# Start-up reordering: first row loads, edge decoding, parameter-column transpose and the first square-root activation

A Trainium2 kernel in raw Bass, reviewed for correctness before it was run.

## The reference

~~~python
import numpy as np
import jax
import jax.numpy as jnp
def _softmax(x, axis=-1):
    return jax.nn.softmax(x, axis=axis)
def _gelu(x):
    return jax.nn.gelu(x, approximate=True)
def _silu(x):
    return jax.nn.silu(x)
def _sigmoid(x):
    return jax.nn.sigmoid(x)
def _layernorm(x, axis=-1, eps=1e-05):
    m = jnp.mean(x, axis=axis, keepdims=True)
    v = jnp.var(x, axis=axis, keepdims=True)
    return (x - m) / jnp.sqrt(v + eps)
def _scatter_add(tgt, idx, src, axis=0):
    return tgt.at[idx].add(src)
def _segment_sum(src, seg, n):
    return jax.ops.segment_sum(src, seg, n)
kernel_name = 'mk_gps_d1_gnn_r8_a7daae'
def setup_inputs(seed: int=0):
    np.random.seed(seed)
    _w = jnp.asarray
    def _rec_inputs():
        import jax
        import jax.numpy as jnp
        _gk = jax.random.key(seed)
        x = -0.0001126 + 1 * jax.random.normal(jax.random.fold_in(_gk, 1), (1250, 768), jnp.float32)
        src = jax.random.randint(jax.random.fold_in(_gk, 2), (20000,), 0, 1250, jnp.int32)
        dst = jax.random.randint(jax.random.fold_in(_gk, 3), (20000,), 0, 1250, jnp.int32)
        _o = jnp.argsort(dst, stable=True)
        src = src[_o]
        dst = dst[_o]
        return (x, src, dst)
    x, src, dst = _rec_inputs()
    def _L0_gnn_setup():
        import jax, jax.numpy as jnp
        import numpy as np
        N = 1250
        E = 20000
        D = 768
        H1, C1 = (4, 192)
        H2, C2 = (2, 96)
        EPS = 1e-05
        NEG_SLOPE = 0.2
        def layer_norm(x, g, b):
            mu = x.mean(-1, keepdims=True)
            var = ((x - mu) ** 2).mean(-1, keepdims=True)
            return (x - mu) * jax.lax.rsqrt(var + EPS) * g + b
        def gat_conv(x, src, dst, W, a_src, a_dst, bias, H, C, n):
            h = (x @ W).reshape(n, H, C)
            s_src = (h * a_src).sum(-1)
            s_dst = (h * a_dst).sum(-1)
            e = jax.nn.leaky_relu(s_src[src] + s_dst[dst], NEG_SLOPE)
            emax = jax.ops.segment_max(e, dst, num_segments=n)
            ee = jnp.exp(e - emax[dst])
            denom = jax.ops.segment_sum(ee, dst, num_segments=n)
            alpha = ee / denom[dst]
            out = jax.ops.segment_sum(alpha[:, :, None] * h[src], dst, num_segments=n)
            return out.reshape(n, H * C) + bias
        key = jax.random.key(seed)
        ks = jax.random.split(key, 16)
        sd = 1.0 / np.sqrt(D)
        inp = {'x': jax.random.normal(ks[0], (N, D), jnp.float32), 'edge_index': jax.random.randint(ks[1], (2, E), 0, N, jnp.int64), 'norm_g': jnp.ones((D,), jnp.float32), 'norm_b': jnp.zeros((D,), jnp.float32), 'W1': jax.random.normal(ks[2], (D, H1 * C1), jnp.float32) * sd, 'a_src1': jax.random.normal(ks[3], (H1, C1), jnp.float32) * sd, 'a_dst1': jax.random.normal(ks[4], (H1, C1), jnp.float32) * sd, 'b1': jnp.zeros((H1 * C1,), jnp.float32), 'W2': jax.random.normal(ks[5], (H1 * C1, H2 * C2), jnp.float32) * sd, 'a_src2': jax.random.normal(ks[6], (H2, C2), jnp.float32) * sd, 'a_dst2': jax.random.normal(ks[7], (H2, C2), jnp.float32) * sd, 'b2': jnp.zeros((H2 * C2,), jnp.float32), 'Wu': jax.random.normal(ks[8], (D + H2 * C2, D), jnp.float32) / np.sqrt(D + H2 * C2), 'bu': jnp.zeros((D,), jnp.float32)}
        return inp
    _L0_gnn_all = _L0_gnn_setup()
    _L0_gnn_in = {k: v for k, v in _L0_gnn_all.items() if k in ('norm_g', 'norm_b', 'W1', 'a_src1', 'a_dst1', 'b1', 'W2', 'a_src2', 'a_dst2', 'b2', 'Wu', 'bu')}
    del _L0_gnn_all
    def _L0_mix_setup():
        import jax, jax.numpy as jnp
        import numpy as np
        NUM_HEADS = 12
        def _reference_tuple_inner(x, w_qkv, w_proj, b_proj):
            B, S, E = x.shape
            H = NUM_HEADS
            D = E // H
            qkv = (x @ w_qkv).reshape(B, S, 3, H, D).transpose(2, 0, 3, 1, 4)
            q, k, v = (qkv[0], qkv[1], qkv[2])
            q = jax.nn.elu(q) + 1.0
            k = jax.nn.elu(k) + 1.0
            kv = jnp.einsum('bhsd,bhse->bhde', k, v)
            k_sum = jnp.sum(k, axis=-2)
            z = 1.0 / jnp.einsum('bhsd,bhd->bhs', q, k_sum)
            out = jnp.einsum('bhsd,bhde->bhse', q, kv) * z[..., None]
            out = out.transpose(0, 2, 1, 3).reshape(B, S, E)
            out = out @ w_proj + b_proj
            return (out, kv)
        key = jax.random.key(seed)
        k1, k2, k3 = jax.random.split(key, 3)
        B, S, E = (8, 512, 768)
        x = jax.random.normal(k1, (B, S, E), dtype=jnp.float32)
        w_qkv = jax.random.normal(k2, (E, 3 * E), dtype=jnp.float32) * 0.02
        w_proj = jax.random.normal(k3, (E, E), dtype=jnp.float32) * 0.02
        b_proj = jnp.zeros((E,), dtype=jnp.float32)
        return {'x': x, 'w_qkv': w_qkv, 'w_proj': w_proj, 'b_proj': b_proj}
    _L0_mix_all = _L0_mix_setup()
    _L0_mix_in = {k: v for k, v in _L0_mix_all.items() if k in ('w_qkv', 'w_proj', 'b_proj')}
    del _L0_mix_all
    def _L0_ffn_setup():
        import jax, jax.numpy as jnp
        import numpy as np
        B, S, D = (4, 1024, 768)
        E = 8
        H = 768
        HS = 384
        TOPK_ROUTED = 2
        key = jax.random.key(seed)
        ks = jax.random.split(key, 10)
        w = lambda k, shape: jax.random.normal(k, shape, dtype=jnp.float32) * 0.02
        return {'x': jax.random.normal(ks[0], (B, S, D), dtype=jnp.float32), 'router_w': w(ks[1], (D, E)), 'w_gate': w(ks[2], (E, D, H)), 'w_up': w(ks[3], (E, D, H)), 'w_down': w(ks[4], (E, H, D)), 'ws_gate': w(ks[5], (D, HS)), 'ws_up': w(ks[6], (D, HS)), 'ws_down': w(ks[7], (HS, D)), 'sg_w': w(ks[8], (D, 1)), 'sg_b': jnp.zeros((1,), jnp.float32)}
    _L0_ffn_all = _L0_ffn_setup()
    _L0_ffn_in = {k: v for k, v in _L0_ffn_all.items() if k in ('router_w', 'w_gate', 'w_up', 'w_down', 'ws_gate', 'ws_up', 'ws_down', 'sg_w', 'sg_b')}
    del _L0_ffn_all
    return {'x': x, 'src': src, 'dst': dst, 'L0_gnn_norm_g': _L0_gnn_in['norm_g'], 'L0_gnn_norm_b': _L0_gnn_in['norm_b'], 'L0_gnn_W1': _L0_gnn_in['W1'], 'L0_gnn_a_src1': _L0_gnn_in['a_src1'], 'L0_gnn_a_dst1': _L0_gnn_in['a_dst1'], 'L0_gnn_b1': _L0_gnn_in['b1'], 'L0_gnn_W2': _L0_gnn_in['W2'], 'L0_gnn_a_src2': _L0_gnn_in['a_src2'], 'L0_gnn_a_dst2': _L0_gnn_in['a_dst2'], 'L0_gnn_b2': _L0_gnn_in['b2'], 'L0_gnn_Wu': _L0_gnn_in['Wu'], 'L0_gnn_bu': _L0_gnn_in['bu'], 'L0_mix_w_qkv': _L0_mix_in['w_qkv'], 'L0_mix_w_proj': _L0_mix_in['w_proj'], 'L0_mix_b_proj': _L0_mix_in['b_proj'], 'L0_ffn_router_w': _L0_ffn_in['router_w'], 'L0_ffn_w_gate': _L0_ffn_in['w_gate'], 'L0_ffn_w_up': _L0_ffn_in['w_up'], 'L0_ffn_w_down': _L0_ffn_in['w_down'], 'L0_ffn_ws_gate': _L0_ffn_in['ws_gate'], 'L0_ffn_ws_up': _L0_ffn_in['ws_up'], 'L0_ffn_ws_down': _L0_ffn_in['ws_down'], 'L0_ffn_sg_w': _L0_ffn_in['sg_w'], 'L0_ffn_sg_b': _L0_ffn_in['sg_b']}
def reference(x, src, dst, L0_gnn_norm_g, L0_gnn_norm_b, L0_gnn_W1, L0_gnn_a_src1, L0_gnn_a_dst1, L0_gnn_b1, L0_gnn_W2, L0_gnn_a_src2, L0_gnn_a_dst2, L0_gnn_b2, L0_gnn_Wu, L0_gnn_bu, L0_mix_w_qkv, L0_mix_w_proj, L0_mix_b_proj, L0_ffn_router_w, L0_ffn_w_gate, L0_ffn_w_up, L0_ffn_w_down, L0_ffn_ws_gate, L0_ffn_ws_up, L0_ffn_ws_down, L0_ffn_sg_w, L0_ffn_sg_b):
    import jax
    import jax.numpy as jnp
    def _L0_gnn_ref(x, edge_index, norm_g, norm_b, W1, a_src1, a_dst1, b1, W2, a_src2, a_dst2, b2, Wu, bu):
        import jax, jax.numpy as jnp
        import numpy as np
        N = 1250
        E = 20000
        D = 768
        H1, C1 = (4, 192)
        H2, C2 = (2, 96)
        EPS = 1e-05
        NEG_SLOPE = 0.2
        def layer_norm(x, g, b):
            mu = x.mean(-1, keepdims=True)
            var = ((x - mu) ** 2).mean(-1, keepdims=True)
            return (x - mu) * jax.lax.rsqrt(var + EPS) * g + b
        def gat_conv(x, src, dst, W, a_src, a_dst, bias, H, C, n):
            h = (x @ W).reshape(n, H, C)
            s_src = (h * a_src).sum(-1)
            s_dst = (h * a_dst).sum(-1)
            e = jax.nn.leaky_relu(s_src[src] + s_dst[dst], NEG_SLOPE)
            emax = jax.ops.segment_max(e, dst, num_segments=n)
            ee = jnp.exp(e - emax[dst])
            denom = jax.ops.segment_sum(ee, dst, num_segments=n)
            alpha = ee / denom[dst]
            out = jax.ops.segment_sum(alpha[:, :, None] * h[src], dst, num_segments=n)
            return out.reshape(n, H * C) + bias
        loops = jnp.arange(N, dtype=edge_index.dtype)
        src = jnp.concatenate([edge_index[0], loops])
        dst = jnp.concatenate([edge_index[1], loops])
        x_norm = layer_norm(x, norm_g, norm_b)
        out1 = gat_conv(x_norm, src, dst, W1, a_src1, a_dst1, b1, H1, C1, N)
        out2 = gat_conv(out1, src, dst, W2, a_src2, a_dst2, b2, H2, C2, N)
        combined = jnp.concatenate([x, out2], axis=-1)
        return combined @ Wu + bu
    def _L0_mix_ref(x, w_qkv, w_proj, b_proj):
        import jax, jax.numpy as jnp
        import numpy as np
        NUM_HEADS = 12
        def _reference_tuple_inner(x, w_qkv, w_proj, b_proj):
            B, S, E = x.shape
            H = NUM_HEADS
            D = E // H
            qkv = (x @ w_qkv).reshape(B, S, 3, H, D).transpose(2, 0, 3, 1, 4)
            q, k, v = (qkv[0], qkv[1], qkv[2])
            q = jax.nn.elu(q) + 1.0
            k = jax.nn.elu(k) + 1.0
            kv = jnp.einsum('bhsd,bhse->bhde', k, v)
            k_sum = jnp.sum(k, axis=-2)
            z = 1.0 / jnp.einsum('bhsd,bhd->bhs', q, k_sum)
            out = jnp.einsum('bhsd,bhde->bhse', q, kv) * z[..., None]
            out = out.transpose(0, 2, 1, 3).reshape(B, S, E)
            out = out @ w_proj + b_proj
            return (out, kv)
        return _reference_tuple_inner(x, w_qkv, w_proj, b_proj)[0]
    def _L0_ffn_ref(x, router_w, w_gate, w_up, w_down, ws_gate, ws_up, ws_down, sg_w, sg_b):
        import jax, jax.numpy as jnp
        import numpy as np
        B, S, D = (4, 1024, 768)
        E = 8
        H = 768
        HS = 384
        TOPK_ROUTED = 2
        probs = jax.nn.softmax(x @ router_w, axis=-1)
        gates, idx = jax.lax.top_k(probs, TOPK_ROUTED)
        gates = gates / jnp.sum(gates, axis=-1, keepdims=True)
        n_exp = router_w.shape[1]
        dense_g = jnp.sum(jax.nn.one_hot(idx, n_exp, dtype=x.dtype) * gates[..., None], axis=-2)
        g = jax.nn.silu(jnp.einsum('bsd,edh->bseh', x, w_gate))
        u = jnp.einsum('bsd,edh->bseh', x, w_up)
        expert_out = jnp.einsum('bseh,ehd->bsed', g * u, w_down)
        routed = jnp.einsum('bse,bsed->bsd', dense_g, expert_out)
        shared = jax.nn.silu(x @ ws_gate) * (x @ ws_up) @ ws_down
        alpha = jax.nn.sigmoid(x @ sg_w + sg_b)
        return alpha * shared + (1.0 - alpha) * routed
    edge_index = jnp.stack([src, dst])
    xn = _layernorm(x, axis=-1)
    x = x + _L0_gnn_ref(xn, edge_index, L0_gnn_norm_g, L0_gnn_norm_b, L0_gnn_W1, L0_gnn_a_src1, L0_gnn_a_dst1, L0_gnn_b1, L0_gnn_W2, L0_gnn_a_src2, L0_gnn_a_dst2, L0_gnn_b2, L0_gnn_Wu, L0_gnn_bu) + _L0_mix_ref(xn[None], L0_mix_w_qkv, L0_mix_w_proj, L0_mix_b_proj)[0]
    x = x + _L0_ffn_ref(_layernorm(x, axis=-1)[None], L0_ffn_router_w, L0_ffn_w_gate, L0_ffn_w_up, L0_ffn_w_down, L0_ffn_ws_gate, L0_ffn_ws_up, L0_ffn_ws_down, L0_ffn_sg_w, L0_ffn_sg_b)[0]
    return x
_drawn_inputs = setup_inputs
def setup_inputs(seed=0):
    import zlib
    import numpy as np
    out = dict(_drawn_inputs(seed))
    spreads = {'L0_gnn_norm_g': (1.0, 0.6),
     'L0_gnn_norm_b': (0.0, 0.1),
     'L0_gnn_b1': (0.0, 0.1),
     'L0_gnn_b2': (0.0, 0.1),
     'L0_gnn_bu': (0.0, 0.1),
     'L0_mix_b_proj': (0.0, 0.1)}
    factors = {'L0_gnn_a_src1': 4.553,
     'L0_gnn_a_dst1': 8.0,
     'L0_gnn_a_src2': 8.0,
     'L0_gnn_a_dst2': 8.0,
     'L0_mix_w_qkv': 8.0,
     'L0_mix_w_proj': 8.0,
     'L0_ffn_sg_w': 6.052}
    for name, (base, spread) in spreads.items():
        noise = np.random.default_rng([zlib.crc32(name.encode()), seed]).standard_normal(out[name].shape)
        drawn = base * np.exp(spread * noise) if base else spread * noise
        out[name] = jnp.asarray(drawn.astype(out[name].dtype))
    for name, factor in factors.items():
        out[name] = (out[name] * factor).astype(out[name].dtype)
    return out
~~~

## The kernel before

This version passed the check below.

Parts that the change does not touch are left out, as marked.

~~~python
from contextlib import ExitStack
import concourse.bass as bass
from concourse import mybir
F32 = mybir.dt.float32
BF16 = mybir.dt.bfloat16
F16 = mybir.dt.float16
I32 = mybir.dt.int32
U32 = mybir.dt.uint32
U16 = mybir.dt.uint16
ALU = mybir.AluOpType
ACT = mybir.ActivationFunctionType
AX = mybir.AxisListType
P = 128
EPS = 1e-5
SLOPE = 0.2
MASKED = -1.0e30
ARENA = 52900
SMALL = 3456
class Chain:
    def __init__(self, eng, sem):
        self.eng, self.sem, self.n = eng, sem, 0
    def __call__(self, ins):
# ... lines 23 to 28 left out
def gps_layer(nc, x, src, dst, norm_g, norm_b, W1, a_src1, a_dst1, b1, W2, a_src2, a_dst2, b2, Wu, bu,
              w_qkv, w_proj, b_proj, router_w, w_gate, w_up, w_down, ws_gate, ws_up, ws_down, sg_w, sg_b,
              out):
    N, D = x.shape
    KD = D // P
    NT = 10
    T = N // NT
    E = src.shape[0]
    EC = E // T
    H1, C1 = a_src1.shape
    H2, C2 = a_src2.shape
    NQ = D // C2
    VW = H2 * (C2 + 1) + 2 * H2
    DG = 3
    G = -(-N // DG)
    GW = -(-G // 4) * 4
    NBK = NT * DG
    CW = DG * G
    NCH = (E + NBK * (P - 1)) // P
    NCH += NCH % 2
    NE = router_w.shape[1]
    HS = ws_gate.shape[1]
    HP = P // 2
    NTM = -(-((2 * N + NE * (HP - 1)) // HP) // 2)
    assert T * NT == N and T * EC == E and T <= P and G <= 512 and NTM % 2 == 1
    assert C1 == 2 * C2 and H1 * C1 == D and NCH == 186
    with ExitStack() as ctx:
        def sem(name):
            return ctx.enter_context(nc.semaphore(name))
        arena = ctx.enter_context(nc.sbuf_tensor("arena", [P, ARENA], F32))
        ps = [ctx.enter_context(nc.psum_tensor(f"bank{i}", [P, 512], F32)) for i in range(8)]
# ... lines 60 to 113 left out
        def scratch(name, shape, dt):
            return nc.dram_tensor(name, shape, dt, kind="Internal").ap()
# ... lines 116 to 121 left out
        XA = 2 * NT
        KL = 3
        LN_GROUPS = [(0, 2), (2, 4), (4, NT)]
        KORDER = [(t, hf) for hf in range(2) for t in range(KL)] + [(t, hf) for t in range(KL, NT) for hf in range(2)]
# ... lines 126 to 128 left out
        XS, KBUF = 20246, 15472
        take = region(COUNTS, MASK - COUNTS)
        BPART = 10
# ... lines 132 to 164 left out
        RC = 16
        RJ = EC // RC
        RE = NT - 4
        assert RE + 4 == RJ
        TC = 8
        NTB = 10
        NSC = EC - NTB * TC
# ... lines 172 to 184 left out
        QN = 2 * T
        NG = NT // 2
# ... lines 187 to 192 left out
        OB = 6
# ... lines 194 to 209 left out
        NPT = 3
# ... lines 211 to 218 left out
        FW = 192
        NF = NT * D // FW
        wchunk = take(2 * KD * FW).rearrange("p (b k n) -> p b k n", b=2, k=KD)
        NX = 5
# ... lines 223 to 230 left out
        HG = HS + NE + 1
        KS = HS // P
# ... lines 233 to 241 left out
        WBO = END - 3 * KD * D
# ... lines 243 to 248 left out
        EWW = KD * D
        EW = [(SMALL + WBO + i * EWW, SMALL + w) for i, w in enumerate((0, EWW, V12 + NT * D + KD * N + KD * HG - EWW))]
        assert NT * D <= 2 * EWW <= NT * D + KD * HS and 6 * D <= KD * N + KD * HG - EWW
        SPARE = [SMALL + 2 * EWW, SMALL + 3 * EWW, SMALL + 2 * EWW]
# ... lines 253 to 287 left out
        NO = 4
# ... lines 289 to 413 left out
        ROWSETS = [("s", 0, H1)] + [("ab", H1 + H2 + 2 * n, 2) for n in range(H1)] + [("s", H1, H2)] \
            + [("ab", H1 + H2 + 2 * n, 2) for n in range(H1, H1 + H2)]
        AB = [1, 2, 3, 4, 6, 7]
        S2 = 5
        PIECES = [(0, 4), (4, 4), (8, 2)]
# ... lines 419 to 427 left out
        SIDE_END = 2
        AHEAD = 6
# ... lines 430 to 441 left out
        CHUNKS = [1, 2, 3, 0, 0, 1, 2, 3]
        NB = NF
# ... lines 444 to 605 left out
        def ffn_pe(pe, xf_turn):
# ... lines 607 to 693 left out
            def tile(j, b):
# ... lines 695 to 705 left out
                else:
                    pe.wait_ge(s_last, 1)
                    tp.transpose(ps[6][:, 0:P], rows_f.to_broadcast([P, P]), ident).then_inc(s_slot_xT, 1)
                h_transposes(j, b, 1)
                pe.wait_ge(s_ew[2], loads)
# ... lines 711 to 726 left out
        def ffn_act(act):
            def take_xf(t):
                act.wait_ge(s_xt, 2 * (NT + t) + 1)
                sc.activation(xfT[:, 0:3, t * T:(t + 1) * T], ps[4][:, 0:3 * T].rearrange("p (k n) -> p k n", k=3),
                              ACT.Copy).then_inc(s_xta, 1)
            act.wait_ge(s_stats, 5)
            sc.activation(std[0:T, 0:5], mv[0:T, 0:5, 1], ACT.Sqrt, bias=epst[0:T]).then_inc(s_std, 1)
            for t in range(3):
                take_xf(t)
            act.wait_ge(s_stats, 6)
            sc.activation(std[0:T, 5:NT], mv[0:T, 5:NT, 1], ACT.Sqrt, bias=epst[0:T]).then_inc(s_std, 1)
            for t in range(NT):
                if t + 3 < NT:
# ... lines 740 to 747 left out
            for t in range(NT):
                act.wait_ge(s_shT, t + 1)
                if t >= 2:
                    act.wait_ge(s_sdn, 2 * (t - 1))
                sc.activation(sg_hT[:, t % 2].rearrange("p k n -> p (k n)"), ps[4 + t % 2][:, 0:KS * T], ACT.Copy).then_inc(s_shTs, 1)
            def load_x(j, b):
                act.dma_start(xgb[:, b], xg_dram[bass.ds(j * P, P)]).then_inc(s_xg[b], 16)
            def take_x(j, b):
                for i in range(2):
                    act.wait_ge(s_slot_xT, 2 * j + 1 + i)
                    sc.activation(xgT[:, b, 3 * i:3 * i + 3].rearrange("p k n -> p (k n)"), ps[6 + i][:, 0:384],
                                  ACT.Copy).then_inc(s_xTs, 1)
            def tile(j, b):
                last = isinstance(j, int) and j == NTM - 1
# ... lines 762 to 766 left out
                act.wait_ge(s_ht, 2 * j + 1)
                sc.activation(hT[:, b, 0:3].rearrange("p k n -> p (k n)"), ps[0][:, 0:384], ACT.Copy).then_inc(s_hTa, 1)
                if not last:
                    take_x(j + 1, 1 - b)
                else:
                    act.wait_ge(s_h, 2 * j)
                    act.wait_ge(s_y, j + 2)
                    sc.activation(gs[:, 1, 0:384], ps[4][:, 0:384], ACT.Copy).then_inc(s_last, 1)
            act.wait_ge(s_rows, 16 * 2 * NT)
            load_x(0, 0)
# ... lines 777 to 779 left out
        def ffn_dve(dve, step, add_out, mean_var):
# ... lines 781 to 868 left out
            dve.wait_ge(s_starts, 3)
            dv.tensor_scalar(estart[0:1], ps[6][0:1, 8:8 + NE], float(HP), None, ALU.mult).then_inc(s_startrow, 1)
            step(dv.tensor_copy(chs[0:T], ps[6][0:T, 9:9 + NE]))
            shared_h(0)
# ... lines 873 to 948 left out
            def list_changes():
# ... lines 950 to 954 left out
                for v in range(5):
                    what = (cht, che)[v] if v < 2 else chc
                    if v >= 2:
                        to = EW[v - 2]
                        step(dv.tensor_scalar(chc[0:1], isr[0:1], float(to[1] - to[0]), float(to[0]), ALU.mult, ALU.add))
                        step.wait()
                        step(stt(out=chc[0:1], in0=chu[0:1], scalar=float(SPARE[v - 2] - to[0]), in1=chc[0:1],
                                 op0=ALU.mult, op1=ALU.add))
                    step.wait()
# ... lines 964 to 1011 left out
            def add_rows(j, h):
# ... lines 1013 to 1015 left out
                for o in range(2):
                    cols = accb[0:HP, h, o * 384:(o + 1) * 384]
                    stt(out=cols, in0=ps[4 + o][HP * h:HP * h + HP, 0:384], scalar=slot_info[0:HP, j, h, 0:1], in1=cols,
                        op0=ALU.mult, op1=ALU.add).then_inc(s_yd, 1)
            def last_rows():
# ... lines 1021 to 1026 left out
                for o in range(2):
                    dve.wait_ge(s_last, 5 + o)
                    cols = accb[:, 0, o * 384:(o + 1) * 384]
                    dv.tensor_tensor(cols, cols, ps[7 - o][:, 0:384], ALU.add).then_inc(s_yd, 1)
            for j in range(NTM - 1):
                take_h(j)
                take_hT(j)
                if j == 0:
                    dve.wait_ge(s_infoin, 32)
                    dv.tensor_copy(rows_f, info_last[:, 1:2].bitcast(I32)).then_inc(s_last, 1)
                    dve.wait_ge(s_last, 1)
                add_rows(j, 0)
                add_rows(j, 1)
            take_h(NTM - 1)
            take_hT(NTM - 1)
            last_rows()
        @block.sync
        def _(sp):
            sp.dma_start(ei[0:T, 0:EC], src.rearrange("(p c) -> p c", p=T)).then_inc(s_edges, 16)
            sp.dma_start(ei[0:T, EC:2 * EC], dst.rearrange("(p c) -> p c", p=T)).then_inc(s_edges, 16)
            def rows_in(g):
                rows_dma(sp, xs[0:T, 2 * g:2 * g + 2], x_rows[:, 2 * g:2 * g + 2], s_x[g])
            def key_weights(hf, done):
                sp.dma_start(wkv[:, 0, :, hf * 384:(hf + 1) * 384],
                             w_qkv[:, D + hf * 384:D + (hf + 1) * 384].rearrange("(k p) n -> p k n", p=P)).then_inc(done, 16)
            rows_in(0)
            key_weights(0, s_wb[0])
            rows_in(1)
            key_weights(1, s_wk1)
            for g in range(2, 5):
                rows_in(g)
            sp.dma_start(wkv[:, 1], w_qkv[:, 2 * D:3 * D].rearrange("(k p) n -> p k n", p=P)).then_inc(s_wb[1], 16)
            sp.wait_ge(s_const, 9)
            sp.dma_start(table_dram.rearrange("(p c) o -> p (c o)", p=P), zeros[:, 0:NCH]).then_inc(s_zero, 16)
            for j in range(NTM):
                sp.dma_start(xg_dram[j * P:(j + 1) * P], zeros).then_inc(s_zero, 16)
            sp.wait_ge(s_xta, XA)
            sp.dma_start(w1[:, :, :], W1.rearrange("(k p) n -> p k n", p=P)).then_inc(s_w1, 16)
            for h in range(H2):
                sp.dma_start(w2x[0:C2, :, h * (C2 + 1):h * (C2 + 1) + C2],
                             W2[:, h * C2:(h + 1) * C2].rearrange("(q p) n -> p q n", p=C2)).then_inc(s_w1, 16)
            sp.dma_start(a2bc[0:C2, 0:2 * C2], a_src2.rearrange("h c -> (h c)").partition_broadcast(C2)).then_inc(s_w1, 16)
            sp.dma_start(a2bc[0:C2, 2 * C2:4 * C2], a_dst2.rearrange("h c -> (h c)").partition_broadcast(C2)).then_inc(s_w1, 16)
            sp.dma_start(xnT_dram, xnT.rearrange("p k n -> p (k n)")).then_inc(s_spill, 16)
            sp.wait_ge(s_scat, 16 * NSC)
# ... lines 1072 to 1126 left out
        def _(pool):
            step = Chain(pool, s_pool)
            pl.memset(rowsin, 0.0).then_inc(s_rowz, 1)
            step(pl.memset(ident, 0.0))
            pl.memset(ones_b, 1.0).then_inc(s_const, 1)
            pl.memset(epst, EPS).then_inc(s_const, 1)
            step(pl.iota(iota_i, pattern=[[1, GW]], base=0, channel_multiplier=0))
            step(pl.memset(tri, 1.0))
            step(pl.memset(triinc, 1.0))
            step(pl.memset(notlower, -1.0))
            step.wait()
            pl.affine_select(out=ident, in_=ident, compare_op=ALU.not_equal, fill=1.0, base=0,
                             pattern=[[-1, P]], channel_multiplier=1).then_inc(s_const, 1)
            pl.tensor_copy(iota, iota_i[:, 0:G]).then_inc(s_const, 1)
            pl.tensor_copy(iota_h, iota_i).then_inc(s_const, 1)
            pl.affine_select(out=tri, in_=tri, compare_op=ALU.is_ge, fill=0.0, base=-1,
                             pattern=[[1, P]], channel_multiplier=-1).then_inc(s_const, 1)
            pl.affine_select(out=triinc, in_=triinc, compare_op=ALU.is_ge, fill=0.0, base=0,
                             pattern=[[1, P]], channel_multiplier=-1).then_inc(s_const, 1)
            pl.affine_select(out=notlower, in_=notlower, compare_op=ALU.is_ge, fill=0.0, base=0,
                             pattern=[[-1, P]], channel_multiplier=1).then_inc(s_const, 1)
            pl.memset(zeros, 0.0).then_inc(s_const, 1)
            pool.wait_ge(s_const, 9)
            step(pl.memset(runmask, 1.0))
            step.wait()
# ... lines 1152 to 1155 left out
                .then_inc(s_padout, 16)
            pool.wait_ge(s_zero, 16 * (NTM + 1))
            pool.wait_ge(s_tabin, 1)
            for c in range(NSC):
                pl.indirect_dma_start(table_dram[:, :], bass.IndirectOffsetOnAxis(ap=slot_i[0:T, c:c + 1], axis=0),
                                      vhw[0:T, NTB * TC + c:NTB * TC + c + 1], None).then_inc(s_scat, 16)
            def source_onehot(j):
                if j >= 2 * OB:
                    pool.wait_ge(s_cps, j - 2 * OB + 1)
                pl.tensor_scalar(ohs[:, (j // OB) % 2, j % OB], iota_h[:, 0:T], srow[:, j:j + 1], None, ALU.is_equal)\
                    .then_inc(s_ohs, 1)
            pool.wait_ge(s_tabin, 3)
            for j in range(NCH):
                source_onehot(j)
            ffn_pool(pool)
        @block.tensor
        def _(pe):
            pe.wait_ge(s_const, 9)
            pe.wait_ge(s_cin, 96)
            tp.transpose(ps[7][:, 0:38], rowsin[0:38, :], ident[0:38, 0:38]).then_inc(s_colps, 1)
            def turn_x(t):
                pe.wait_ge(s_xn, t + 1)
                for hf in range(2):
                    if t:
                        pe.wait_ge(s_xta, 2 * (t - 1) + hf + 1)
                    for i in range(3):
                        k = 3 * hf + i
                        ins = tp.transpose(ps[2 + hf][:, i * T:(i + 1) * T], xs[0:T, t, k * P:(k + 1) * P], ident[0:T, 0:T])
                    ins.then_inc(s_xt, 1)
            def edge_counts():
                pe.wait_ge(s_oh, 5)
                pe.wait_ge(s_upto, NBK // BPART)
                tp.matmul(ps[6][0:NBK, 0:1], upto[0:T, :, EC - 1], ones_b[0:T, 0:1], start=True, stop=True).then_inc(s_cnt, 1)
            def edge_starts():
                pe.wait_ge(s_chunks, 1)
                pe.wait_ge(s_cols, 1)
                tp.matmul(ps[7][0:1, 0:NBK], chb.bitcast(BF16)[0:NBK, 0:1], tri[0:NBK, 0:NBK], start=True, stop=True)
                tp.matmul(ps[7][0:NBK, 32:33], triinc[0:NBK, 0:NBK], chb.bitcast(BF16)[0:NBK, 0:1],
# ... lines 1194 to 1230 left out
                for pr in range(KD):
                    ins = tp.matmul(ps[4 + pr // 3][:, (pr % 3) * 129:(pr % 3) * 129 + 129],
                                    kbuf[t % 4][0:T, pr * P:(pr + 1) * P], vbuf[0:T, t % 2, pr, :],
                                    start=(t == 0 and pr % 3 == 0), stop=(t == NT - 1 and pr % 3 == 2),
                                    skip_group_check=True)
                ins.then_inc(s_kvused, 1)
            def key_product(t, hf):
                i = key_at(t, hf)
                pe.wait_ge(s_xta, 2 * t + 2)
                pe.wait_ge(s_wb[0] if hf == 0 else s_wk1, 16)
                if i >= 2:
                    pe.wait_ge(s_kexp, i - 1)
                for k in range(KD):
                    ins = tp.matmul(ps[i % 2][0:T, 0:384], xnT[:, k, t * T:(t + 1) * T],
                                    wkv[:, 0, k, hf * 384:(hf + 1) * 384], start=(k == 0), stop=(k == KD - 1))
                ins.then_inc(s_kps, 1)
            turn_x(0)
            turn_x(1)
            key_product(0, 0)
            key_product(1, 0)
            turn_x(2)
            turn_x(3)
            key_product(2, 0)
            key_product(0, 1)
            edge_counts()
            key_product(1, 1)
            edge_starts()
            key_product(2, 1)
            for t in range(4, NT):
                turn_x(t)
                edge_rank(t - 4)
            pe.wait_ge(s_xta, XA)
            g = 2
            for t in range(NT):
                for hf in range(2):
                    if t == 0:
                        pe.wait_ge(s_wb[1], 16)
# ... lines 1268 to 1295 left out
            def w1_turn(h, i):
# ... lines 1297 to 1303 left out
                for b in range(3):
                    ins = tp.transpose(ps[i % 2][0:C2, b * P:(b + 1) * P], w1[:, 3 * (i % 2) + b, c:c + C2], ident)
                ins.then_inc(s_w1t, 1)
            def w12_product(h, kp):
# ... lines 1308 to 1370 left out
            def turn_rows(i, col):
# ... lines 1372 to 1379 left out
                turned[0] = i + 1
                tp.transpose(ps[5][0:ROWSETS[i][2] * NT, 0:T], col, ident[0:T, 0:T]).then_inc(s_rowps, 1)
            def turn_mix(t):
                pe.wait_ge(s_mixn, 2 * t + 2)
# ... lines 1384 to 1480 left out
            def turn_out(h, i):
# ... lines 1482 to 1486 left out
                for d in range(m):
                    ins = tp.transpose(ps[bank][0:C2, d * T:(d + 1) * T], out2[0:T, a + d, h, :], ident[0:T, 0:T])
                ins.then_inc(s_o2p, 1)
            def sides2(h, st):
# ... lines 1491 to 1517 left out
            def xf_turn(t):
                pe.wait_ge(s_xf, t + 1)
                for hf in range(2):
                    if t:
                        pe.wait_ge((s_xta, s_xtd)[hf], (XA, 0)[hf] + t)
                    for i in range(3):
                        k = 3 * hf + i
                        ins = tp.transpose(ps[4 + hf][:, i * T:(i + 1) * T], xf[0:T, t, k * P:(k + 1) * P], ident[0:T, 0:T])
                    ins.then_inc(s_xt, 1)
            for t in range(7):
                gnn_out(t)
            for t in range(3):
                xf_turn(t)
                gnn_out(7 + t)
            ffn_pe(pe, xf_turn)
        @block.scalar
        def _(act):
            act.wait_ge(s_rowz, 1)
            act.dma_start(rowsin[0:6], norm_g.rearrange("(k p) -> k p", p=P)).then_inc(s_cin, 16)
            act.dma_start(rowsin[6:12], norm_b.rearrange("(k p) -> k p", p=P)).then_inc(s_cin, 16)
            act.dma_start(rowsin[12:20, 0:C2], b1.rearrange("(k p) -> k p", p=C2)).then_inc(s_cin, 16)
            act.dma_start(rowsin[20:28, 0:C2], a_src1.rearrange("h (f p) -> (h f) p", p=C2)).then_inc(s_cin, 16)
            act.dma_start(rowsin[28:36, 0:C2], a_dst1.rearrange("h (f p) -> (h f) p", p=C2)).then_inc(s_cin, 16)
            act.dma_start(rowsin[36:38, 0:C2], b2.rearrange("(k p) -> k p", p=C2)).then_inc(s_cin, 16)
            act.wait_ge(s_const, 9)
            act.wait_ge(s_colps, 1)
            sc.activation(cols, ps[7][:, 0:38], ACT.Copy).then_inc(s_cols, 1)
            def ln_std(n):
                lo, hi = LN_GROUPS[n]
                act.wait_ge(s_stats, n + 1)
                sc.activation(std[0:T, lo:hi], mv[0:T, lo:hi, 1], ACT.Sqrt, bias=epst[0:T]).then_inc(s_std, 1)
            def take_x(t):
                for hf in range(2):
                    act.wait_ge(s_xt, 2 * t + hf + 1)
                    sc.activation(xnT[:, 3 * hf:3 * hf + 3, t * T:(t + 1) * T],
                                  ps[2 + hf][:, 0:3 * T].rearrange("p (k n) -> p k n", k=3), ACT.Copy).then_inc(s_xta, 1)
            def key_exp(t, hf):
                i = key_at(t, hf)
                act.wait_ge(s_kps, i + 1)
                if i >= 2:
                    act.wait_ge(s_kfeat, i - 1)
                sc.activation(kexp[0:T, i % 2], ps[i % 2][0:T, 0:384], ACT.Exp)
                sc.activation(krelu[0:T, i % 2], ps[i % 2][0:T, 0:384], ACT.Relu).then_inc(s_kexp, 1)
            ln_std(0)
            take_x(0)
            take_x(1)
            ln_std(1)
            key_exp(0, 0)
            key_exp(1, 0)
            take_x(2)
            take_x(3)
            key_exp(2, 0)
            key_exp(0, 1)
            ln_std(2)
            key_exp(1, 1)
            key_exp(2, 1)
            for t in range(4, NT):
                take_x(t)
            act.wait_ge(s_stats, 4)
            sc.activation(std2[0:T], var2[0:T], ACT.Sqrt, bias=epst[0:T]).then_inc(s_std, 1)
            for t in range(NT):
                if t == 2:
                    act.wait_ge(s_rankfree, RJ)
                    act.wait_ge(s_starts, 2)
                    sc.activation(words(SMALL + COUNTS, CW16)[0:T], zeros[0:T, 0:1].to_broadcast([T, CW16]), ACT.Copy).then_inc(s_cz, 1)
                for hf in range(2):
                    act.wait_ge(s_vps, 2 * t + hf + 1)
                    if t >= 2:
                        act.wait_ge(s_kvused, t - 1)
                    sc.activation(vbuf[0:T, t % 2, 3 * hf:3 * hf + 3, 0:P], ps[2 + hf][0:T, 0:384].rearrange("p (k n) -> p k n", k=3),
                                  ACT.Copy).then_inc(s_vsb, 1)
                if t + KL < NT:
                    for hf in range(2):
                        key_exp(t + KL, hf)
            def take_w1t(h, i):
                act.wait_ge(s_w1t, 4 * h + i + 1)
                if h >= 2:
                    act.wait_ge(s_w12p, 3 * (h - 1))
                sc.activation(w1T[0:C2, h % 2, i // 2, 0:384], ps[0][0:C2, 0:384], ACT.Copy).then_inc(s_w1ta, 1)
            act.wait_ge(s_tabin, 3)
            act.wait_ge(s_kvused, NT)
            take_w1t(0, 0)
            take_w1t(0, 2)
            for h in range(H1):
                for kp in range(3):
                    g = 3 * h + kp
                    act.wait_ge(s_w12p, g + 1)
                    for i in range(2):
                        k = 2 * kp + i
                        sc.activation(w12x[:, k, h, :], ps[2 + g % 2][:, i * VW:(i + 1) * VW], ACT.Copy,
                                      scale=gcol[:, k:k + 1]).then_inc(s_w12a, 1)
                    if h + 1 < H1 and kp == 0:
# ... lines 1610 to 1613 left out
            for t in range(NT):
                for hf in range(2):
                    q = 2 * t + hf
                    act.wait_ge(s_h1p, q + 1)
                    sc.activation(v12[0:T, t, 2 * hf:2 * hf + 2], ps[q % 4][0:T, 0:2 * VW].rearrange("p (h n) -> p h n", h=2),
                                  ACT.Copy, scale=rstd2[0:T, t:t + 1]).then_inc(s_h1, 1)
            def take_mixT(t):
                for hf in range(2):
                    act.wait_ge(s_mixTp, 2 * t + hf + 1)
                    sc.activation(mixT[:, 3 * hf:3 * hf + 3, t * T:(t + 1) * T],
                                  ps[4 + hf][:, 0:3 * T].rearrange("p (k n) -> p k n", k=3), ACT.Copy).then_inc(s_mixT, 1)
            def take_rows(i):
                kind, at, n = ROWSETS[i]
                act.wait_ge(s_rowps, i + 1)
                if i:
                    act.wait_ge(s_rowout, 16 * i)
                sc.activation(rowst[0:n * NT, 0:T], ps[5][0:n * NT, 0:T], ACT.Copy).then_inc(s_row, 1)
                act.wait_ge(s_row, i + 1)
                act.dma_start(rows_dram[at:at + n].rearrange("h (t p) -> (h t) p", t=NT), rowst[0:n * NT, 0:T]).then_inc(s_rowout, 16)
# ... lines 1633 to 1660 left out
            def count_floats(st):
                if st >= 2:
                    act.wait_ge(s_mskT, st - 1)
                sc.activation(tbuf[0:T, st % 2], counts[0:T, st, 0:N], ACT.Copy).then_inc(s_cf, 1)
            act.wait_ge(s_acc, NCH)
            act.wait_ge(s_cz, NT + 1)
# ... lines 1667 to 1708 left out
                sc.activation(out2T[0:C2, h, a * T:(a + m) * T], ps[4 if h == 0 else (0, 1, 4)[i]][0:C2, 0:m * T], ACT.Identity,
                              bias=b2col[0:C2, h:h + 1]).then_inc(s_o2, 1)
            def aside2(h, st):
                if h == 1 and 7 <= st < NT:
                    take_out(0, st - 7)
            act.wait_ge(s_spill, 16)
            heads(H1, 0, lambda h, st: None)
            take_rows(S2)
            for h in range(H2):
                score_row(H1 + h)
            heads(H2, H1, aside2)
            for i in range(3):
                take_out(1, i)
            ffn_act(act)
        @block.vector
        def _(dve):
            step = Chain(dve, s_dve)
            stt = dv.scalar_tensor_tensor
            dve.wait_ge(s_edges, 32)
            step(dv.tensor_copy(ef[0:T], ei[0:T]))
            step.wait()
            step(dv.tensor_scalar(pi[0:T], ef[0:T], 6554.0, None, ALU.mult))
            step.wait()
            step(dv.tensor_scalar(ei[0:T], pi[0:T], 16, None, ALU.arith_shift_right))
            step.wait()
            step(dv.tensor_copy(pf[0:T], ei[0:T]))
            step.wait()
            step(stt(out=tf[0:T], in0=pf[0:T], scalar=-float(NT), in1=ef[0:T], op0=ALU.mult, op1=ALU.add))
            step(dv.tensor_scalar(vh[0:T, 0], pf[0:T, 0:EC], 1.0, None, ALU.add))
            step.wait()
            step(stt(out=nd[0:T], in0=tf[0:T, EC:2 * EC], scalar=float(T), in1=pf[0:T, EC:2 * EC], op0=ALU.mult, op1=ALU.add))
            step.wait()
            step(dv.tensor_scalar(dgf[0:T], nd[0:T], float(G), None, ALU.is_ge))
            step.wait()
            step(stt(out=dgf[0:T], in0=nd[0:T], scalar=float(2 * G), in1=dgf[0:T], op0=ALU.is_ge, op1=ALU.add))
            step.wait()
            step(stt(out=nd[0:T], in0=dgf[0:T], scalar=-float(G), in1=nd[0:T], op0=ALU.mult, op1=ALU.add))
            step(stt(out=dgf[0:T], in0=tf[0:T, 0:EC], scalar=float(DG), in1=dgf[0:T], op0=ALU.mult, op1=ALU.add))
            step.wait()
            step(dv.tensor_scalar(vh[0:T, 1], nd[0:T], 1.0, None, ALU.add))
            dve.wait_ge(s_const, 9)
            def half(row, i):
                return row[:, i * 384:(i + 1) * 384] if len(row.shape) == 2 else row[:, 2 * i:2 * i + 2]
            def row_stats(xt, t):
                for i in range(2):
                    ins = dv.bn_stats(stats[0:T, t, 6 * i:6 * i + 6], half(xt[0:T, t], i))
                step(ins)
            def mean_var(lo, hi):
                step.wait()
                for t in range(lo, hi):
                    ins = dv.bn_aggr(mv[0:T, t, :], stats[0:T, t, :])
                return ins
            def bucket_onehots(g):
                cs = slice(32 * g, 32 * g + 32)
                dv.tensor_tensor(onehot[0:T, :, cs], iota[0:T, 0:NBK].unsqueeze(2).to_broadcast([T, NBK, 32]),
                                 dgf[0:T, cs].unsqueeze(1).to_broadcast([T, NBK, 32]), ALU.is_equal).then_inc(s_oh, 1)
            def group_stats(g):
                dve.wait_ge(s_x[g], 32)
                for t in range(2 * g, 2 * g + 2):
                    row_stats(xs, t)
            def ln_mean_var(n):
                lo, hi = LN_GROUPS[n]
                mean_var(lo, hi).then_inc(s_stats, 1)
            def normalise_rows(n):
                lo, hi = LN_GROUPS[n]
                dve.wait_ge(s_std, n + 1)
                step(dv.reciprocal(rstd[0:T, lo:hi], std[0:T, lo:hi]))
                step.wait()
                for t in range(lo, hi):
# ... lines 1778 to 1786 left out
            def bucket_chunks():
                dve.wait_ge(s_cnt, 1)
                chi = chb.bitcast(I32)
                step(dv.tensor_scalar(chi[0:NBK, 1:2], ps[6][0:NBK, 0:1], float(P - 1), None, ALU.add))
                step.wait()
                step(dv.tensor_scalar(chi[0:NBK, 2:3], chi[0:NBK, 1:2], 7, None, ALU.arith_shift_right))
                step.wait()
                dv.tensor_copy(chb.bitcast(BF16)[0:NBK, 0:1], chi[0:NBK, 2:3]).then_inc(s_chunks, 1)
            def bucket_starts():
                dve.wait_ge(s_starts, 1)
                dv.tensor_scalar(startrow[0:1, 0:NBK], ps[7][0:1, 0:NBK], float(P), None, ALU.mult).then_inc(s_startrow, 1)
                step(dv.tensor_copy(junk8[0:NBK, 0:1], ps[7][0:NBK, 32:33]))
                step.wait()
                dv.tensor_scalar(cmpb[0:NBK, 0:NCH], iota[0:NBK, 0:NCH], junk8[0:NBK, 0:1], None, ALU.is_ge).then_inc(s_startrow, 1)
            def edge_rank(j):
                dve.wait_ge(s_rank, j + 1)
# ... lines 1803 to 1808 left out
            def edge_slots():
                step.wait()
                step(dv.tensor_copy(ei[0:T, 0:EC], rank[0:T]))
                step.wait()
                step(dv.tensor_scalar(pi[0:T, 0:EC], ei[0:T, 0:EC], P - 1, None, ALU.bitwise_and))
                step(dv.tensor_scalar(pi[0:T, EC:2 * EC], ei[0:T, 0:EC], 7, None, ALU.arith_shift_right))
                step.wait()
                step(dv.tensor_copy(loh[0:T], pi[0:T, 0:EC]))
                step(dv.tensor_copy(hih[0:T], pi[0:T, EC:2 * EC]))
                stt(out=slot_i[0:T], in0=pi[0:T, NTB * TC:EC], scalar=float(NCH), in1=pi[0:T, EC + NTB * TC:2 * EC],
                    op0=ALU.mult, op1=ALU.add).then_inc(s_tabin, 1)
                dve.wait_ge(s_starts, 2)
                dv.tensor_scalar(offs_i[0:1], ps[6][0:1, 0:NCH], float(NBK - 1), float(G), ALU.min, ALU.mult).then_inc(s_offs, 1)
            def table_onehots(i):
                b = i % 2
# ... lines 1824 to 1831 left out
                step.wait()
                step(dv.tensor_tensor(lov[0:T, b, 0], ohlo[0:T, b], vh[0:T, 0, cs].unsqueeze(2).to_broadcast([T, TC, P]), ALU.mult))
                dv.tensor_tensor(lov[0:T, b, 1], ohlo[0:T, b], vh[0:T, 1, cs].unsqueeze(2).to_broadcast([T, TC, P]), ALU.mult)\
                    .then_inc(s_tb, 1)
            def w2_columns(i):
# ... lines 1837 to 1842 left out
                else:
                    step.wait()
                    dv.tensor_reduce(w2x[0:C2, :, 2 * C2 + 2:VW], a2prod[0:C2].rearrange("p q s h c -> p q (s h) c"), AX.X, ALU.add)\
                        .then_inc(s_w2a, 1)
                    dve.wait_ge(s_cols, 1)
                    for s in range(2):
                        dv.tensor_copy(w2x[0:C2, :, C2 + s * (C2 + 1):C2 + s * (C2 + 1) + 1],
                                       a1col[0:C2, NQ * s:NQ * (s + 1)].unsqueeze(2)).then_inc(s_w2a, 1)
                    dve.wait_ge(s_w2a, 3)
            def edge_work(g):
                if g in (2, 3):
                    for j in range(RE + 2 * (g - 2), RE + 2 * (g - 1)):
                        edge_rank(j)
                if g == 3:
                    edge_slots()
                if g in (30, 31):
                    w2_columns(g - 30)
                if 8 <= g < 8 + 2 * NTB and g % 2 == 0:
                    table_onehots((g - 8) // 2)
            def key_feature(t, hf):
                i = key_at(t, hf)
                dve.wait_ge(s_kexp, i + 1)
                if t >= 4:
                    dve.wait_ge(s_kvused, t - 3)
                stt(out=kbuf[t % 4][0:T, hf * 384:(hf + 1) * 384], in0=kexp[0:T, i % 2], scalar=1.0,
                    in1=krelu[0:T, i % 2], op0=ALU.min, op1=ALU.add).then_inc(s_kfeat, 1)
            bucket_onehots(0)
            group_stats(0)
            ln_mean_var(0)
            bucket_onehots(1)
            normalise_rows(0)
            bucket_onehots(2)
            bucket_onehots(3)
            group_stats(1)
            ln_mean_var(1)
            bucket_onehots(4)
            normalise_rows(1)
            key_feature(0, 0)
            edges_up_to(0)
            group_stats(2)
            key_feature(1, 0)
            edges_up_to(1)
            group_stats(3)
            edges_up_to(2)
            key_feature(2, 0)
            group_stats(4)
            ln_mean_var(2)
            key_feature(0, 1)
            bucket_chunks()
            normalise_rows(2)
            bucket_starts()
            key_feature(1, 1)
            step(dv.tensor_tensor(var2[0:T], mv[0:T, :, 1], rstd[0:T], ALU.mult))
            step.wait()
            dv.tensor_tensor(var2[0:T], var2[0:T], rstd[0:T], ALU.mult).then_inc(s_stats, 1)
            dv.memset(vbuf[0:T, :, :, P:P + 1], 1.0).then_inc(s_vones, 1)
            key_feature(2, 1)
            for j in range(RE):
                edge_rank(j)
# ... lines 1902 to 1904 left out
            for t in range(NT):
# ... lines 1906 to 1908 left out
                if t + KL < NT:
                    for hf in range(2):
                        key_feature(t + KL, hf)
                        edge_work(g)
                        g += 1
            for k in range(KD):
# ... lines 1915 to 1917 left out
                else:
                    ins = stt(out=nbw1, in0=w1[:, k], scalar=bcol[:, k:k + 1], in1=nbw1, op0=ALU.mult, op1=ALU.add)
                if k < KD - 1:
                    step(ins)
# ... lines 1922 to 1924 left out
            rest = scattered.bitcast(F16).rearrange("p (c v) -> p v c", v=2)
            stt(out=srow, in0=ps[7][:, 0:NCH], scalar=-1.0, in1=rest[:, 0], op0=ALU.add, op1=ALU.add).then_inc(s_tabin, 1)
            stt(out=dcol, in0=ps[7][:, NCH:2 * NCH], scalar=-1.0, in1=rest[:, 1], op0=ALU.add, op1=ALU.add).then_inc(s_tabin, 1)
            dve.wait_ge(s_tabin, 3)
            dve.wait_ge(s_cz, 1)
            for t in range(NT):
                dv.tensor_copy(counts[0:T, t, t * T:(t + 1) * T], ident[0:T, 0:T]).then_inc(s_cz, 1)
            dve.wait_ge(s_cz, NT + 1)
            counted = [0]
# ... lines 1934 to 2057 left out
            def heads(H, first, score, rows_out, late, start_units, sides):
# ... lines 2059 to 2064 left out
                def dst_rows(n):
# ... lines 2066 to 2075 left out
                    step.wait()
                    stt(out=abrow[0:T, 0], in0=sdst, scalar=SLOPE, in1=mt[0:T], op0=ALU.mult, op1=ALU.subtract).then_inc(s_dst, 1)
                def weigh(n, st):
                    j = n * NT + st
# ... lines 2080 to 2178 left out
_INS = ['x', 'src', 'dst', 'L0_gnn_norm_g', 'L0_gnn_norm_b', 'L0_gnn_W1', 'L0_gnn_a_src1', 'L0_gnn_a_dst1', 'L0_gnn_b1',
# ... lines 2180 to 2182 left out
_OUTS = [((1250, 768), 'float32')]
def kernel(**inputs):
# ... lines 2185 to 2190 left out
    for name in _INS:
        a = _np.ascontiguousarray(inputs[name])
        arrays[f"in_{name}_dram"] = a
        args.append(nc.dram_tensor(f"in_{name}_dram", a.shape, _mybir.dt.from_np(a.dtype), kind="ExternalInput").ap())
    for i, (shape, dtype) in enumerate(_OUTS):
        dt = _mybir.dt.from_np(_np.dtype(dtype))
        args.append(nc.dram_tensor(f"out_{i}_dram", shape, dt, kind="ExternalOutput").ap())
# ... lines 2198 to 2202 left out
~~~

## The change

The change shortens the path to the first layer norm. The first pair of row tiles is loaded before the edge lists. VectorE computes their statistics first and decodes the edges while it would otherwise wait for later tiles and key products. The transpose of the small parameter rows moves behind the first two row-tile transposes. A throwaway square root on ScalarE brings in the activation table before the real standard deviations are due.

~~~diff
--- before.py
+++ after.py
@@ -1041,16 +1041,16 @@
             take_hT(NTM - 1)
             last_rows()
         @block.sync
         def _(sp):
-            sp.dma_start(ei[0:T, 0:EC], src.rearrange("(p c) -> p c", p=T)).then_inc(s_edges, 16)
-            sp.dma_start(ei[0:T, EC:2 * EC], dst.rearrange("(p c) -> p c", p=T)).then_inc(s_edges, 16)
             def rows_in(g):
                 rows_dma(sp, xs[0:T, 2 * g:2 * g + 2], x_rows[:, 2 * g:2 * g + 2], s_x[g])
             def key_weights(hf, done):
                 sp.dma_start(wkv[:, 0, :, hf * 384:(hf + 1) * 384],
                              w_qkv[:, D + hf * 384:D + (hf + 1) * 384].rearrange("(k p) n -> p k n", p=P)).then_inc(done, 16)
             rows_in(0)
+            sp.dma_start(ei[0:T, 0:EC], src.rearrange("(p c) -> p c", p=T)).then_inc(s_edges, 16)
+            sp.dma_start(ei[0:T, EC:2 * EC], dst.rearrange("(p c) -> p c", p=T)).then_inc(s_edges, 16)
             key_weights(0, s_wb[0])
             rows_in(1)
             key_weights(1, s_wk1)
             for g in range(2, 5):
@@ -1170,10 +1170,11 @@
             ffn_pool(pool)
         @block.tensor
         def _(pe):
             pe.wait_ge(s_const, 9)
-            pe.wait_ge(s_cin, 96)
-            tp.transpose(ps[7][:, 0:38], rowsin[0:38, :], ident[0:38, 0:38]).then_inc(s_colps, 1)
+            def turn_columns():
+                pe.wait_ge(s_cin, 96)
+                tp.transpose(ps[7][:, 0:38], rowsin[0:38, :], ident[0:38, 0:38]).then_inc(s_colps, 1)
             def turn_x(t):
                 pe.wait_ge(s_xn, t + 1)
                 for hf in range(2):
                     if t:
@@ -1245,8 +1246,9 @@
                                     wkv[:, 0, k, hf * 384:(hf + 1) * 384], start=(k == 0), stop=(k == KD - 1))
                 ins.then_inc(s_kps, 1)
             turn_x(0)
             turn_x(1)
+            turn_columns()
             key_product(0, 0)
             key_product(1, 0)
             turn_x(2)
             turn_x(3)
@@ -1539,10 +1541,12 @@
             act.dma_start(rowsin[20:28, 0:C2], a_src1.rearrange("h (f p) -> (h f) p", p=C2)).then_inc(s_cin, 16)
             act.dma_start(rowsin[28:36, 0:C2], a_dst1.rearrange("h (f p) -> (h f) p", p=C2)).then_inc(s_cin, 16)
             act.dma_start(rowsin[36:38, 0:C2], b2.rearrange("(k p) -> k p", p=C2)).then_inc(s_cin, 16)
             act.wait_ge(s_const, 9)
-            act.wait_ge(s_colps, 1)
-            sc.activation(cols, ps[7][:, 0:38], ACT.Copy).then_inc(s_cols, 1)
+            sc.activation(std[0:T, 0:1], epst[0:T], ACT.Sqrt)
+            def take_columns():
+                act.wait_ge(s_colps, 1)
+                sc.activation(cols, ps[7][:, 0:38], ACT.Copy).then_inc(s_cols, 1)
             def ln_std(n):
                 lo, hi = LN_GROUPS[n]
                 act.wait_ge(s_stats, n + 1)
                 sc.activation(std[0:T, lo:hi], mv[0:T, lo:hi, 1], ACT.Sqrt, bias=epst[0:T]).then_inc(s_std, 1)
@@ -1560,8 +1564,9 @@
                 sc.activation(krelu[0:T, i % 2], ps[i % 2][0:T, 0:384], ACT.Relu).then_inc(s_kexp, 1)
             ln_std(0)
             take_x(0)
             take_x(1)
+            take_columns()
             ln_std(1)
             key_exp(0, 0)
             key_exp(1, 0)
             take_x(2)
@@ -1723,31 +1728,33 @@
         @block.vector
         def _(dve):
             step = Chain(dve, s_dve)
             stt = dv.scalar_tensor_tensor
-            dve.wait_ge(s_edges, 32)
-            step(dv.tensor_copy(ef[0:T], ei[0:T]))
-            step.wait()
-            step(dv.tensor_scalar(pi[0:T], ef[0:T], 6554.0, None, ALU.mult))
-            step.wait()
-            step(dv.tensor_scalar(ei[0:T], pi[0:T], 16, None, ALU.arith_shift_right))
-            step.wait()
-            step(dv.tensor_copy(pf[0:T], ei[0:T]))
-            step.wait()
-            step(stt(out=tf[0:T], in0=pf[0:T], scalar=-float(NT), in1=ef[0:T], op0=ALU.mult, op1=ALU.add))
-            step(dv.tensor_scalar(vh[0:T, 0], pf[0:T, 0:EC], 1.0, None, ALU.add))
-            step.wait()
-            step(stt(out=nd[0:T], in0=tf[0:T, EC:2 * EC], scalar=float(T), in1=pf[0:T, EC:2 * EC], op0=ALU.mult, op1=ALU.add))
-            step.wait()
-            step(dv.tensor_scalar(dgf[0:T], nd[0:T], float(G), None, ALU.is_ge))
-            step.wait()
-            step(stt(out=dgf[0:T], in0=nd[0:T], scalar=float(2 * G), in1=dgf[0:T], op0=ALU.is_ge, op1=ALU.add))
-            step.wait()
-            step(stt(out=nd[0:T], in0=dgf[0:T], scalar=-float(G), in1=nd[0:T], op0=ALU.mult, op1=ALU.add))
-            step(stt(out=dgf[0:T], in0=tf[0:T, 0:EC], scalar=float(DG), in1=dgf[0:T], op0=ALU.mult, op1=ALU.add))
-            step.wait()
-            step(dv.tensor_scalar(vh[0:T, 1], nd[0:T], 1.0, None, ALU.add))
-            dve.wait_ge(s_const, 9)
+            def edges_as_float():
+                dve.wait_ge(s_edges, 32)
+                step(dv.tensor_copy(ef[0:T], ei[0:T]))
+            def edge_places():
+                step.wait()
+                step(dv.tensor_scalar(pi[0:T], ef[0:T], 6554.0, None, ALU.mult))
+                step.wait()
+                step(dv.tensor_scalar(ei[0:T], pi[0:T], 16, None, ALU.arith_shift_right))
+                step.wait()
+                step(dv.tensor_copy(pf[0:T], ei[0:T]))
+                step.wait()
+                step(stt(out=tf[0:T], in0=pf[0:T], scalar=-float(NT), in1=ef[0:T], op0=ALU.mult, op1=ALU.add))
+                step(dv.tensor_scalar(vh[0:T, 0], pf[0:T, 0:EC], 1.0, None, ALU.add))
+                step.wait()
+                step(stt(out=nd[0:T], in0=tf[0:T, EC:2 * EC], scalar=float(T), in1=pf[0:T, EC:2 * EC], op0=ALU.mult, op1=ALU.add))
+                step.wait()
+                step(dv.tensor_scalar(dgf[0:T], nd[0:T], float(G), None, ALU.is_ge))
+                step.wait()
+                step(stt(out=dgf[0:T], in0=nd[0:T], scalar=float(2 * G), in1=dgf[0:T], op0=ALU.is_ge, op1=ALU.add))
+                step.wait()
+                step(stt(out=nd[0:T], in0=dgf[0:T], scalar=-float(G), in1=nd[0:T], op0=ALU.mult, op1=ALU.add))
+                step(stt(out=dgf[0:T], in0=tf[0:T, 0:EC], scalar=float(DG), in1=dgf[0:T], op0=ALU.mult, op1=ALU.add))
+                step.wait()
+                step(dv.tensor_scalar(vh[0:T, 1], nd[0:T], 1.0, None, ALU.add))
+                dve.wait_ge(s_const, 9)
             def half(row, i):
                 return row[:, i * 384:(i + 1) * 384] if len(row.shape) == 2 else row[:, 2 * i:2 * i + 2]
             def row_stats(xt, t):
                 for i in range(2):
@@ -1865,23 +1872,25 @@
                 if t >= 4:
                     dve.wait_ge(s_kvused, t - 3)
                 stt(out=kbuf[t % 4][0:T, hf * 384:(hf + 1) * 384], in0=kexp[0:T, i % 2], scalar=1.0,
                     in1=krelu[0:T, i % 2], op0=ALU.min, op1=ALU.add).then_inc(s_kfeat, 1)
-            bucket_onehots(0)
             group_stats(0)
             ln_mean_var(0)
+            edges_as_float()
+            normalise_rows(0)
+            edge_places()
+            bucket_onehots(0)
+            group_stats(1)
+            ln_mean_var(1)
             bucket_onehots(1)
-            normalise_rows(0)
+            normalise_rows(1)
+            key_feature(0, 0)
             bucket_onehots(2)
             bucket_onehots(3)
-            group_stats(1)
-            ln_mean_var(1)
+            key_feature(1, 0)
             bucket_onehots(4)
-            normalise_rows(1)
-            key_feature(0, 0)
             edges_up_to(0)
             group_stats(2)
-            key_feature(1, 0)
             edges_up_to(1)
             group_stats(3)
             edges_up_to(2)
             key_feature(2, 0)
~~~

## The check

The check is the build for the chip, then a run in the instruction-level simulator with its race detector on. The run must end, and the outputs must be finite and agree with the reference within bounds. The ways it can end:

A. it passes
B. a data race: two accesses to the same memory (SBUF, PSUM or DRAM) that nothing orders, a PSUM bank conflict among them
C. a semaphore race: a wait that different increments can meet, or an increment or clear that is not ordered with a wait and can change what the wait sees
D. deadlock or hang: instructions wait on each other for ever, whether the build finds the cycle, the simulator stops, or the run times out
E. NaN or inf turns up in an output or on the way
F. wrong values: finite, but they differ from the reference by more than the check allows
G. a read of memory that was never written or still holds another tile's data, or an access out of bounds
H. the build refuses the kernel: no space, an operand or instruction that the hardware rules do not allow, or a check of the builder such as low-precision accumulation
I. the chip stops the program with an error

## The review, before the run

**Sqrt into `std` (least trusted).** `sc.activation(std[0:T, 0:1], epst[0:T], ACT.Sqrt)` carries no increment, and `ln_std(0)` later writes `std[0:T, 0:2]` over it.
- The wait between them, `s_stats` ≥ 1, comes from VectorE, which has not yet observed ScalarE. Only ScalarE program order separates the two writes.
- The passing version already relies on in-order completion there: the `kexp` activation has no increment and is published by the one on `krelu`.
- VectorE also already has an unwaited write-after-read: `nd` reads `dgf`, then `dgf` is rewritten.
- Nothing reads the throwaway value; the reciprocal waits for `s_std` ≥ 1, after column 0 is rewritten.
- `epst` is covered by `s_const` ≥ 9. Nine increments exist: `ones_b`, `epst`, `ident`, `iota`, `iota_h`, `tri`, `triinc`, `notlower`, `zeros`.
- `s_std` counts are unchanged.

**Bank 7.** PE writes it in `turn_columns`, ScalarE reads it after `s_colps`, and PE rewrites it in `edge_starts` behind `pe.wait_ge(s_cols, 1)`. Apart from `bucket_starts`, which reads the products of `edge_starts` after waiting on `s_starts`, no other visible early step uses bank 7. Safe.

**Deadlock, PE against ScalarE.**
- PE runs `turn_x(0)`, `turn_x(1)`, `turn_columns`, `key_product(0,0)`.
- ScalarE runs `ln_std(0)`, `take_x(0)`, `take_x(1)`, `take_columns`, `ln_std(1)`.
- `turn_x(1)` needs `s_xta` 1 and 2 from `take_x(0)`. The 96 of `s_cin` come from six DMAs issued first. No cycle.

**Deadlock, VectorE.**
- `key_feature(0,0)` needs `s_kexp` ≥ 1, hence `ln_std(1)` and `s_stats` ≥ 2. `ln_mean_var(1)` comes earlier on VectorE.
- `key_feature(1,0)` needs `s_kexp` ≥ 2. `key_product(1,0)` needs `s_xta` ≥ 4, so only tiles 0 and 1.
- `key_exp(2,0)` and `key_exp(0,1)` need `s_kfeat` 1 and 2, both now produced earlier.
- PE reaches `edge_counts` after four key products; `edges_up_to(2)` does not depend on it. `bucket_chunks` still follows `key_feature(0,1)`.

**Edge data.**
- Two DMAs give `s_edges` 32, and `edges_as_float` waits for 32.
- `edge_places` opens with `step.wait()`, covering `ef`. Its final `dgf` write is followed by another `step.wait()` before `bucket_onehots(0)`.
- `dve.wait_ge(s_const, 9)` still precedes the first `iota` read.
- `s_oh` still reaches five before `edges_up_to(0)`. That helper's body is not shown. Formerly `normalise_rows(1)`, with its `step.wait()`, stood between the last one-hot and it. Now they are adjacent, so it must wait on `s_oh` itself. The author waits on VectorE's own counters elsewhere (`s_w2a`, `s_cz`, `s_tabin`), so this is likely.

**Arena reuse.** Three lifetimes now overlap in new ways.
- The temporaries `ef`, `pf`, `tf`, `nd` overlap `take_x(0)` and `take_x(1)` writing `xnT`. `kexp` stays behind `edge_places` through `s_stats` ≥ 2.
- `dgf` must survive the `kbuf` writes of `key_feature(0,0)` and `(1,0)`. The `COUNTS` region is cleared by ScalarE while `kbuf` is in use, so these regions look separate. The placement of `dgf` is not visible.
- `rowsin` is read after `xnT` starts to fill, and `stats`/`mv` are written before VectorE has waited on `s_const`. An alias of `rowsin` with `xnT`, or of `iota_i` with `stats`, would race; nothing shown suggests either.

**Same-engine read-after-write.** The Vector engine page of the Trainium skill says program order does not make such a read safe.
- `stats` is protected by `step.wait()` in `mean_var`.
- `mv` is protected through `s_stats`, then `s_std`.
- `rstd` is protected by the `step.wait()` after the reciprocal.

**Shapes and numerics.** The throwaway operands are [125, 1] on both sides, and the input is 1e-5. All arithmetic is the same as before, only reordered, so finite and matching values follow if lifetimes hold.

Chances: A 74%, B 13%, C 1%, D 2%, E 1%, F 6%, G 1%, H 1%, I 1%.

Forecast: A.

## The result

The version failed with a data race.

~~~text
RaceCondition: Single-core race (core 0)
WRITE(arena) without proper synchronization with prior op WRITE(arena) which is Activation instruction #7, but this WRITE is only synchronized with Activation instructions through #0.
Prior Instruction I-7004 : ACT Activation wait:S[const_ready]>=9 out=[dt.float32@arena_set+2276:[[52900, 125], [1, 1]]] in=[dt.float32@arena_set+2135:[[52900, 125], [1, 1]], 0, 1, 0] func=ActivationFunctionType.Sqrt 
Current Instruction I-7006 : ACT Activation wait:S[ln_stats]>=1 out=[dt.float32@arena_set+2276:[[52900, 125], [1, 2]]] in=[dt.float32@arena_set+2257:[[52900, 125], [2, 2]], dt.float32@arena_set+2135:[[52900, 125], [1, 1]], 1, 0] func=ActivationFunctionType.Sqrt  update:S[ln_std]++1
~~~

## The repair

A later version passed the same check. Against the failing version:

~~~diff
--- before.py
+++ after.py
@@ -1536,19 +1536,19 @@
         def _(act):
             act.wait_ge(s_rowz, 1)
             act.dma_start(rowsin[0:6], norm_g.rearrange("(k p) -> k p", p=P)).then_inc(s_cin, 16)
             act.dma_start(rowsin[6:12], norm_b.rearrange("(k p) -> k p", p=P)).then_inc(s_cin, 16)
             act.dma_start(rowsin[12:20, 0:C2], b1.rearrange("(k p) -> k p", p=C2)).then_inc(s_cin, 16)
             act.dma_start(rowsin[20:28, 0:C2], a_src1.rearrange("h (f p) -> (h f) p", p=C2)).then_inc(s_cin, 16)
             act.dma_start(rowsin[28:36, 0:C2], a_dst1.rearrange("h (f p) -> (h f) p", p=C2)).then_inc(s_cin, 16)
             act.dma_start(rowsin[36:38, 0:C2], b2.rearrange("(k p) -> k p", p=C2)).then_inc(s_cin, 16)
             act.wait_ge(s_const, 9)
-            sc.activation(std[0:T, 0:1], epst[0:T], ACT.Sqrt)
+            sc.activation(junk8[0:T, 0:1], epst[0:T], ACT.Sqrt)
             def take_columns():
                 act.wait_ge(s_colps, 1)
                 sc.activation(cols, ps[7][:, 0:38], ACT.Copy).then_inc(s_cols, 1)
             def ln_std(n):
                 lo, hi = LN_GROUPS[n]
                 act.wait_ge(s_stats, n + 1)
                 sc.activation(std[0:T, lo:hi], mv[0:T, lo:hi, 1], ACT.Sqrt, bias=epst[0:T]).then_inc(s_std, 1)
             def take_x(t):
                 for hf in range(2):
~~~

## Why

**The fault.** The change added this line to ScalarE's program:

`sc.activation(std[0:T, 0:1], epst[0:T], ACT.Sqrt)`

It has no `.then_inc`. The first call `ln_std(0)` has `lo, hi = 0, 2` and then writes `std[0:T, 0:2]` after a single wait, `act.wait_ge(s_stats, n + 1)`, which is `s_stats` ≥ 1.

Both outputs in the message start at `arena_set+2276`. The first is one element wide on 125 partitions and the second is two wide, so they share column 0 of `std`. The prior instruction is the throwaway root: it waits for `S[const_ready]>=9`, reads `epst` at 2135, and shows no update. The current instruction is `ln_std(0)`: it waits for `S[ln_stats]>=1` and updates `S[ln_std]`.

The wait does not order the two writes. `s_stats` is raised by VectorE in `ln_mean_var(0)`. Before that point VectorE runs only `group_stats(0)`, whose visible wait is on `s_x[0]`, a row-load semaphore. No shown increment on that path is raised after the throwaway root completes.

The throwaway root also has no increment of its own that ScalarE could wait on. The checker therefore reports that the second write "is only synchronized with Activation instructions through #0", while the earlier write is #7. It does not accept ScalarE's program order as ordering between two writes.

The rewrite of another ScalarE buffer in this kernel, `kexp`, carries a semaphore chain. `key_exp` rewrites `kexp[0:T, i % 2]` only after `act.wait_ge(s_kfeat, i - 1)`. VectorE raises that count after waiting on `s_kexp`, which ScalarE raised. The throwaway root had no such chain.

Before the change no earlier write to `std` is shown, so `ln_std(0)` had no shown write to be ordered against.

**The repair.** Its one line moves the destination to `junk8[0:T, 0:1]`. The two square roots no longer share bytes, so the reported pair is gone.

The new destination has one later writer in the lines shown, `step(dv.tensor_copy(junk8[0:NBK, 0:1], ps[7][0:NBK, 32:33]))` in `bucket_starts`. VectorE reaches it after `normalise_rows(0)`, which waits for `s_std` ≥ 1. ScalarE raises `s_std` in `ln_std(0)`, after the throwaway root in its program. `bucket_starts` also waits on `s_starts`, and PE waits on `s_cols` before it issues the products of `edge_starts`.

This is a cure and does not merely silence the check: in the lines shown no unordered overlapping write remains at that place, and the root still runs. The rest of the reordering is unchanged in the passing version. The moved loads, `turn_columns`, `take_columns`, `edges_as_float` and `edge_places` therefore do not by themselves fail the check.

Giving the throwaway root an increment and making ScalarE wait for it before `ln_std(0)` should also order the writes (not run).

**What stays open.** The evidence does not show which instruction the checker numbers #0, or how it counts to #7. Whether the throwaway root gains any time is not shown either.

## On a chip

No run shown settles it. If the throwaway write landed last, column 0 of `std` would hold about 0.0032 (the root of 1e-5) and that tile's reciprocal would be about 316. The Trainium skill's PSUM page calls ScalarE's queue strict FIFO, and the second root also waits on VectorE's statistics, so real harm looks unlikely, but nothing shown rules on two writes by one engine to the same bytes.

## The review in hindsight

The review found the exact pair, called it the least trusted place, and wrote: "Only ScalarE program order separates the two writes." It then set the doubt aside with two precedents, gave B 13% and forecast A.

Neither precedent is the same case. The `kexp` activation without an increment is published to VectorE by the later increment on `krelu`, and VectorE waits for it. In the new code ScalarE waits on nothing that follows from the throwaway root before it writes `std` again. The `nd` and `dgf` pair is a write after a read, not a write after a write. That the checker would treat two writes by one engine the same way was assumed.

The code held a closer comparison. `key_exp` rewrites its buffer only behind `s_kfeat`, which carries ScalarE's earlier increment back to ScalarE. Asking which increment plays that part for `std` column 0 gives none in the lines shown, and that was a strong reason to expect a race before any run.

The checks of bank 7, the edge counters and the engine order agree with the repaired version, which keeps all of them and passes.

## What to carry to other kernels

When a throwaway instruction is added to warm an engine other than TensorE, treat its output as a real write: find the next writer of those bytes and the wait or explicit drain that orders the two, even on the same engine. This race detector did not take ScalarE program order as ordering between two overlapping writes, and a wait on another engine's increment helps only if that increment follows, directly or through further engines, from one raised at or after the completion of the first write. A passing case with a write after a read, or with a later increment that the consumer waits on, does not vouch for it. A scratch destination is worth considering when its next writer already sits behind a wait that follows from the throwaway write; its earlier writers and readers need the same check.
